# A change to a kernel

A Trainium2 kernel in Tile for eight cores. Each change is traced through the code before it is run; then its result is given, and at the end why.

## The inputs

From the reference program:

~~~python
kernel_name = 'mk_xattn_ffn_d1_seqx_r4_a95ef8'
~~~

The reference program's inputs, by name, type and shape, before any split over the cores:

~~~text
x: bfloat16 [8, 256, 512]
ctx_512: bfloat16 [8, 256, 128]
L0_ffn_gate_w: bfloat16 [512, 8]
L0_ffn_w_gate: bfloat16 [8, 512, 352]
L0_ffn_w_up: bfloat16 [8, 512, 352]
L0_ffn_w_down: bfloat16 [8, 352, 512]
L0_ffn_sw_gate: bfloat16 [512, 704]
L0_ffn_sw_up: bfloat16 [512, 704]
L0_ffn_sw_down: bfloat16 [704, 512]
~~~

## The kernel

This version passes the check below.

~~~python
import concourse.bass as bass
import concourse.tile as tile
from concourse import mybir
from concourse.masks import make_identity
from concourse.libnrt import PhysicalAddress
from concourse.replica_groups import get_dma_mask_from_physical, logical_to_physical_core_id
ACT = mybir.ActivationFunctionType
ALU = mybir.AluOpType
BF = mybir.dt.bfloat16
F32 = mybir.dt.float32
I32 = mybir.dt.int32
MESH = ("core_a", "core_b", "hbm")
def input_shard_spec():
    return {"x": (MESH, None, None), "ctx_512": (MESH, None, None)}
def route_to(arm, rank):
    first = arm.logical - arm.logical % 8
    phys = logical_to_physical_core_id(first + rank, arm.node_id_4)
    pa = PhysicalAddress.from_phys(phys)
    return pa.pnc, arm.pa.rid, get_dma_mask_from_physical(arm.pa.phys, phys)
def kernel(tc, ins, outs):
    nc = tc.nc
    x, ctx, out = ins["x"], ins["ctx_512"], outs[0]
    with (
        tc.sbuf_pool(name="wts", bufs=1) as wp,
        tc.sbuf_pool(name="const", bufs=1) as cp,
        tc.sbuf_pool(name="work", bufs=2) as sp,
        tc.sbuf_pool(name="hid", bufs=3) as hp,
        tc.psum_pool(name="ps_sc", bufs=2) as ps_sc,
        tc.psum_pool(name="ps_1", bufs=1) as ps_1,
        tc.psum_pool(name="ps_m", bufs=1) as ps_m,
    ):
        x_sb = cp.tile([128, 2, 512], BF, name="x_sb")
        nc.sync.dma_start(x_sb[:, 0, :], x[0, 0:128, :])
        ctx_sb = cp.tile([128, 2, 128], BF, name="ctx_sb")
        nc.scalar.dma_start(ctx_sb[:], ctx[0].rearrange("(p n) c -> p n c", n=2))
        nc.sync.dma_start(x_sb[:, 1, :], x[0, 128:256, :])
        gw = wp.tile([128, 4, 8], BF, name="gw")
        nc.sync.dma_start(gw[:], ins["L0_ffn_gate_w"].rearrange("(k p) e -> p k e", p=128))
        wg_s = wp.tile([128, 4, 704], BF, name="wg_s")
        wu_s = wp.tile([128, 4, 704], BF, name="wu_s")
        wd_s = wp.tile([128, 6, 512], BF, name="wd_s")
        nc.sync.dma_start(wg_s[:], ins["L0_ffn_sw_gate"].rearrange("(k p) h -> p k h", p=128))
        nc.sync.dma_start(wu_s[:], ins["L0_ffn_sw_up"].rearrange("(k p) h -> p k h", p=128))
        nc.sync.dma_start(wd_s[:, 0:5, :], ins["L0_ffn_sw_down"][0:640, :].rearrange("(t p) d -> p t d", p=128))
        nc.sync.dma_start(wd_s[0:64, 5, :], ins["L0_ffn_sw_down"][640:704, :])
        wdn = ins["L0_ffn_w_down"].rearrange("e h d -> (e h) d")
        wg_r = wp.tile([128, 4, 2816], BF, name="wg_r")
        wu_r = wp.tile([128, 4, 2816], BF, name="wu_r")
        wd_r = wp.tile([128, 22, 512], BF, name="wd_r")
        for e in range(8):
            nc.sync.dma_start(wg_r[:, :, e * 352 : (e + 1) * 352], ins["L0_ffn_w_gate"][e].rearrange("(k p) h -> p k h", p=128))
            nc.sync.dma_start(wu_r[:, :, e * 352 : (e + 1) * 352], ins["L0_ffn_w_up"][e].rearrange("(k p) h -> p k h", p=128))
            a, b = (352 * e) // 128, (352 * (e + 1)) // 128
            nc.sync.dma_start(wd_r[:, a:b, :], wdn[a * 128 : b * 128, :].rearrange("(t p) d -> p t d", p=128))
        E_T = mybir.EngineType
        with tc.manual_schedule(engines={E_T.PE, E_T.Activation, E_T.DVE, E_T.Pool}):
            _body(tc, nc, out, x_sb, ctx_sb, gw, wg_s, wu_s, wd_s, wg_r, wu_r, wd_r, cp, sp, hp, ps_sc, ps_1, ps_m)
K2_MAX = 192.0
def _body(tc, nc, out, x_sb, ctx_sb, gw, wg_s, wu_s, wd_s, wg_r, wu_r, wd_r, cp, sp, hp, ps_sc, ps_1, ps_m):
    E_T = mybir.EngineType
    jm = cp.tile([128, 128], I32, name="jm")
    nc.gpsimd.iota(jm[:], pattern=[[1, 128]], base=0, channel_multiplier=-1)
    pidx = cp.tile([128, 1], I32, name="pidx")
    nc.gpsimd.iota(pidx[:], pattern=[[0, 1]], base=0, channel_multiplier=1)
    jidx = cp.tile([128, 8], I32, name="jidx")
    nc.gpsimd.iota(jidx[:], pattern=[[1, 8]], base=0, channel_multiplier=0)
    vaug = cp.tile([128, 2, 8, 32], BF, name="vaug")
    nc.gpsimd.memset(vaug[:], 1.0)
    mhalf = cp.tile([128, 1], F32, name="mhalf")
    nc.vector.memset(mhalf[:], -0.5)
    junk = cp.tile([128, 512], BF, name="junk")
    nc.vector.memset(junk[:], 0.0)
    ones = cp.tile([128, 1], BF, name="ones")
    nc.vector.memset(ones[:], 1.0)
    ident = cp.tile([128, 128], BF, name="ident")
    nc.vector.tensor_scalar(ident[:], jm[:], 0, None, ALU.is_equal)
    hidx = cp.tile([128, 1], I32, name="hidx")
    nc.vector.tensor_scalar(hidx[:], pidx[:], 4, None, ALU.logical_shift_right)
    msk = cp.tile([128, 8], F32, name="msk")
    nc.vector.tensor_tensor(msk[:], hidx[:].broadcast_to([128, 8]), jidx[:], ALU.is_equal)
    def warm(n, pool=ps_m, tag="m"):
        w = pool.tile([128, 512], F32, name="warm", tag=tag)
        for _ in range(n):
            nc.tensor.matmul(w[:], lhsT=ident[:], rhs=junk[:], start=True, stop=True)
    sq = cp.tile([128, 16, 16], F32, name="sq")
    nc.scalar.activation(sq[:].rearrange("p h d -> p (h d)"), ctx_sb[:].rearrange("p n c -> p (n c)"), ACT.Square)
    warm(5)
    kT_ps = ps_1.tile([128, 2, 128], BF, name="kT_ps", tag="sch")
    for tt in range(2):
        nc.tensor.transpose(kT_ps[:, tt, :], ctx_sb[:, tt, :], ident[:])
    kT = cp.tile([128, 8, 256], BF, name="kT")
    def keys(js, on_dve=False):
        for j in js:
            if on_dve:
                nc.vector.tensor_scalar(kT[:, j, :], kT_ps[:].rearrange("p a b -> p (a b)"), msk[:, j : j + 1], None, ALU.mult)
                continue
            nc.scalar.activation(kT[:, j, :], kT_ps[:].rearrange("p a b -> p (a b)"), ACT.Copy, scale=msk[:, j : j + 1])
    keys((0, 2))
    qs, qT = {}, {}
    n_st = {}
    def rstd_of(mv):
        rs = sp.tile([128, 1], F32, name="rs")
        ve = sp.tile([128, 1], F32, name="ve")
        nc.vector.tensor_scalar(ve[:], mv[:, 1:2], 1e-5, None, ALU.add)
        nc.gpsimd.tensor_tensor(rs[:], ve[:], mhalf[:], ALU.pow)
        return rs
    def stats(st):
        st6 = sp.tile([128, 6], F32, name="st6")
        nc.vector.bn_stats(st6[:], x_sb[:, st, :])
        mv = sp.tile([128, 2], F32, name="mv")
        nc.vector.bn_aggr(mv[:], st6[:])
        n_st[st] = (mv, rstd_of(mv))
    def queries(st):
        mv, rs = n_st[st]
        q = cp.tile([128, 2, 4, 8, 16], BF, name=f"q{st}")
        nc.vector.tensor_scalar(
            q[:, 0].rearrange("p g j d -> p j g d"), x_sb[:, st, :].rearrange("p (j g d) -> p j g d", j=8, g=4), mv[:, 0:1], rs[:], ALU.subtract, ALU.mult
        )
        nc.vector.tensor_copy(q[:, 1].rearrange("p g j d -> p (g j d)"), q[:, 0].rearrange("p g j d -> p (g j d)"))
        qs[st] = q
    qps = {}
    def queries_t(st, p):
        if st == 0:
            qps[st, p] = ps_1.tile([128, 4, 128], BF, name="qT_ps", tag="y")
        elif p == 0:
            two = ps_1.tile([128, 2, 512], BF, name="qT2_ps", tag="y")
            for i in range(2):
                qps[st, i] = two[:, i, :].rearrange("p (g s) -> p g s", g=4)
        transposes(qps[st, p], qs[st], p)
    def transposes(dst, q, p):
        for g in range(4):
            nc.tensor.transpose(dst[:, g, :], q[:, p, g].rearrange("p j d -> p (j d)"), ident[:])
    def queries_e(st, p, on_act=False):
        if p == 0:
            qT[st] = cp.tile([128, 2, 512], BF, name=f"qT{st}")
        src = qps[st, p][:, :, :].rearrange("p g s -> p (g s)")
        if on_act == "half":
            nc.vector.tensor_copy(qT[st][:, p, 0:256], src[:, 0:256])
            nc.scalar.activation(qT[st][:, p, 256:512], src[:, 256:512], ACT.Copy)
        elif on_act:
            nc.scalar.activation(qT[st][:, p, :], src, ACT.Copy)
        else:
            nc.vector.tensor_copy(qT[st][:, p, :], src)
    flag1 = cp.tile([1, 1], I32, name="flag1")
    regs = []
    def check_keys():
        k2 = sp.tile([128, 16], F32, name="k2")
        nc.vector.reduce_sum(k2[:], sq[:], axis=mybir.AxisListType.X)
        ok = sp.tile([128, 16], BF, name="ok")
        ok1 = sp.tile([128, 1], BF, name="ok1")
        nc.vector.tensor_scalar(ok[:], k2[:], K2_MAX, None, ALU.is_le, op1=ALU.add, accum_out=ok1[:])
        cnt = ps_m.tile([1, 1], F32, name="cnt", tag="m")
        nc.tensor.matmul(cnt[:], lhsT=ok1[:], rhs=ones[:], start=True, stop=True)
        nc.scalar.activation(flag1[:], cnt[:], ACT.Copy)
    def load_flag():
        regs.append(nc.values_load(flag1[0:1, 0:1], engines=[E_T.PE, E_T.DVE], skip_runtime_bounds_check_because="only compared with a constant"))
    def shift_scores(st):
        with tc.If(regs[0] < 2048, preferred_fallthrough_block=False):
            q = qs[st]
            raw = sp.tile([128, 512], BF, name="raw")
            nc.vector.tensor_copy(raw[:], qps[st, 0][:, :, :].rearrange("p g s -> p (g s)"))
            km = sp.tile([128, 256], BF, name="km")
            on = sp.tile([128, 1], F32, name="on")
            oi = sp.tile([128, 1], I32, name="oi")
            neg = sp.tile([128, 4, 8], F32, name="neg")
            nc.vector.tensor_scalar(oi[:], pidx[:], -2, None, ALU.bitwise_and)
            for j in range(8):
                nc.vector.tensor_scalar(km[:], kT[:, j, :], msk[:, j : j + 1], None, ALU.mult)
                nc.vector.tensor_scalar(on[:], oi[:], 16 * (j ^ 1), None, ALU.is_equal)
                nc.vector.tensor_scalar(kT[:, j, :], km[:], on[:], None, ALU.add)
                sc = ps_sc.tile([128, 4, 256], F32, name="sc_t", tag="sc")
                for g in range(4):
                    nc.tensor.matmul(sc[:, g, :], lhsT=raw[:, g * 128 : g * 128 + 128], rhs=km[:], start=True, stop=True)
                nc.vector.reduce_max(neg[:, :, j], sc[:], axis=mybir.AxisListType.X, negate=True)
            hi = sp.tile([128, 4, 8], BF, name="hi")
            nc.vector.tensor_copy(hi[:], neg[:])
            for p in range(2):
                for i in range(4):
                    j = 2 * i + p
                    nc.vector.tensor_copy(q[:, p, :, j ^ 1, 0], hi[:, :, j])
                    nc.vector.tensor_tensor(q[:, p, :, j ^ 1, 1], neg[:, :, j], hi[:, :, j], ALU.subtract)
            transposes(qps[st, 0], q, 0)
    Es, x1s, s6s, xTs, cbs, mvs = {}, {}, {}, {}, {}, {}
    CH = [(rr, p, tt) for rr in range(2) for p in range(2) for tt in range(2)]
    def att_init(st):
        Es[st] = cp.tile([128, 2, 8, 4, 128], BF, name=f"E{st}")
        x1s[st] = cp.tile([128, 512], F32, name=f"x1_{st}")
        s6s[st] = cp.tile([128, 4, 6], F32, name=f"st6b{st}")
    def chunk(st, c, alone=False):
        chunk_exp(st, c, chunk_mm(st, c, alone))
    def chunk_exp(st, c, sc):
        rr, p, tt = CH[c]
        Ev = Es[st][:].rearrange("p n (r q) g s -> p n r q (g s)", q=2)
        nc.scalar.activation(Ev[:, tt, rr * 2 : rr * 2 + 2, p, :], sc[:], ACT.Exp, scale=0.25)
    def chunk_mm(st, c, alone):
        rr, p, tt = CH[c]
        if alone:
            sc = ps_1.tile([128, 2, 512], F32, name="sch", tag="sch")
        else:
            sc = ps_sc.tile([128, 2, 512], F32, name="sc", tag="sc")
        for r2 in range(2):
            j = 4 * rr + 2 * r2 + p
            if c == 0 or st == 1 and c >= 5:
                r = slice(32 * (j // 2), 32 * (j // 2) + 32)
                nc.tensor.matmul(sc[:, r2, :], lhsT=kT[r, j, tt * 128 : tt * 128 + 128], rhs=qT[st][r, p, :], start=True, stop=True, tile_position=(r.start, 0))
            else:
                nc.tensor.matmul(sc[:, r2, :], lhsT=kT[:, j, tt * 128 : tt * 128 + 128], rhs=qT[st][:, p, :], start=True, stop=True)
        return sc
    pvs = {}
    def pv_mm(st, rr, ps, pool=ps_m, tag="m"):
        pv = pool.tile([128, len(ps), 8, 17], F32, name="pv", tag=tag)
        pvs[st, rr, ps] = pv
        for i, p in enumerate(ps):
            for r2 in range(2):
                j = 4 * rr + 2 * r2 + p
                for g in range(4):
                    for tt in range(2):
                        nc.tensor.matmul(pv[:, i, r2 * 4 + g, :], lhsT=Es[st][:, tt, j, g, :], rhs=vaug[:, tt, j, 0:17], start=tt == 0, stop=tt == 1)
    def pv_t(rr):
        o = ps_m.tile([128, 512], F32, name="oT_ps", tag="m")
        for tt in range(2):
            for c in range(4):
                j = 4 * rr + c
                nc.tensor.matmul(
                    o[32 * c : 32 * c + 32, :], lhsT=vaug[:, tt, j, :], rhs=Es[1][:, tt, j].rearrange("t g s -> t (g s)"),
                    start=tt == 0, stop=tt == 1, tile_position=(0, 32 * c),
                )
        oT = sp.tile([128, 512], BF, name="oT")
        nc.scalar.activation(oT[:], o[:], ACT.Copy)
        return oT
    def pv_back(rr, oT):
        pv = ps_m.tile([128, 4, 4, 32], BF, name="pvb", tag="m")
        for g in range(4):
            nc.tensor.transpose(pv[:, g].rearrange("s c d -> s (c d)"), oT[:, g * 128 : g * 128 + 128], ident[:])
        rec = sp.tile([128, 4, 4, 1], F32, name="rec_b")
        nc.vector.reciprocal(rec[:], pv[:, :, :, 16:17])
        at = sp.tile([128, 4, 4, 16], F32, name="at_b")
        nc.vector.tensor_tensor(at[:], pv[:, :, :, 0:16], rec[:].broadcast_to([128, 4, 4, 16]), ALU.mult)
        h = slice(rr * 256, rr * 256 + 256)
        v4 = lambda t: t[:, h].rearrange("s (c g d) -> s g c d", c=4, g=4)
        nc.vector.tensor_tensor(v4(x1s[1][:]), at[:], v4(x_sb[:, 1, :]), ALU.add)
        for i in range(2):
            nc.vector.bn_stats(s6s[1][:, rr * 2 + i, :], x1s[1][:, rr * 256 + i * 128 : rr * 256 + i * 128 + 128])
    def att_out(st, *pieces):
        recs, ats = [], []
        half = lambda t, rr, ps: t.rearrange("s (r q c) -> s q r c", r=4, q=2)[:, ps[0] : ps[-1] + 1, 2 * rr : 2 * rr + 2, :]
        for rr, ps in pieces:
            rec = sp.tile([128, len(ps), 8, 1], F32, name=f"rec{len(ps)}")
            nc.vector.reciprocal(rec[:], pvs[st, rr, ps][:, :, :, 16:17])
            recs.append(rec)
        for (rr, ps), rec in zip(pieces, recs):
            n = len(ps)
            at = sp.tile([128, n, 8, 16], F32, name=f"at{n}")
            nc.vector.tensor_tensor(at[:], pvs[st, rr, ps][:, :, :, 0:16], rec[:].broadcast_to([128, n, 8, 16]), ALU.mult)
            ats.append(at)
        for (rr, ps), at in zip(pieces, ats):
            nc.vector.tensor_tensor(half(x1s[st][:], rr, ps), at[:].rearrange("s q (r g) d -> s q r (g d)", r=2), half(x_sb[:, st, :], rr, ps), ALU.add)
        for rr, ps in pieces:
            for p in ps:
                nc.vector.bn_stats(s6s[st][:, rr * 2 + p, :], half(x1s[st][:], rr, (p,))[:, 0])
    def ln2(st):
        mv = sp.tile([128, 2], F32, name="mvb")
        nc.vector.bn_aggr(mv[:], s6s[st][:])
        mvs[st] = (mv, rstd_of(mv))
    xns = {}
    def xnorm(st):
        mv, rs = mvs[st]
        xns[st] = sp.tile([128, 512], BF, name="xn")
        for rr in range(2):
            h = slice(rr * 256, rr * 256 + 256)
            nc.vector.tensor_scalar(xns[st][:, h], x1s[st][:, h], mv[:, 0:1], rs[:], ALU.subtract, ALU.mult)
    def xt(st, banks):
        xT = cp.tile([128, 4, 128], BF, name=f"xT{st}")
        n = 4 // len(banks)
        for i, (pool, tag) in enumerate(banks):
            xT_ps = pool.tile([128, n, 128], BF, name="xT_ps", tag=tag)
            for k in range(n):
                nc.tensor.transpose(xT_ps[:, k, :], xns[st][:, (i * n + k) * 128 : (i * n + k + 1) * 128], ident[:])
            nc.vector.tensor_copy(xT[:, i * n : i * n + n, :], xT_ps[:])
        xTs[st] = xT
    combs = {}
    def route(st, pool, tag):
        xT = xTs[st]
        lg = pool.tile([128, 8], F32, name="lg", tag=tag)
        for k in range(4):
            nc.tensor.matmul(lg[:], lhsT=xT[:, k, :], rhs=gw[:, k, :], start=k == 0, stop=k == 3)
        lgs = sp.tile([128, 8], F32, name="lgs")
        nc.vector.tensor_copy(lgs[:], lg[:])
        top = sp.tile([128, 8], F32, name="top")
        nc.vector.max(top[:], lgs[:])
        sh = sp.tile([128, 8], F32, name="sh")
        nc.vector.tensor_scalar(sh[:], lgs[:], top[:, 0:1], None, ALU.subtract)
        ex = sp.tile([128, 8], F32, name="ex")
        sm = sp.tile([128, 1], F32, name="sm")
        nc.scalar.activation(ex[:], sh[:], ACT.Exp, accum_out=sm[:])
        mk = sp.tile([128, 8], F32, name="mk")
        nc.vector.tensor_scalar(mk[:], lgs[:], top[:, 1:2], 0.5, ALU.is_ge, ALU.mult)
        rc = sp.tile([128, 1], F32, name="rc")
        nc.vector.reciprocal(rc[:], sm[:])
        comb = sp.tile([128, 8], BF, name="comb")
        nc.vector.scalar_tensor_tensor(comb[:], ex[:], rc[:], mk[:], ALU.mult, ALU.mult)
        combs[st] = comb
    def spread_dma(st):
        c_ps = ps_m.tile([8, 128], BF, name="c_ps", tag="m")
        nc.tensor.transpose(c_ps[:], combs[st][:], ident[:])
        cT = sp.tile([8, 128], BF, name="cT")
        nc.vector.tensor_copy(cT[:], c_ps[:])
        row = tc.dram_tile([8, 128], BF, name="row")
        nc.gpsimd.dma_start(row[:], cT[:])
        cbs[st] = cp.tile([128, 8, 128], BF, name=f"cb{st}")
        nc.gpsimd.dma_start(cbs[st][:], row[:].rearrange("e t -> (e t)").rearrange("(o e t) -> o e t", o=1, e=8).broadcast_to([128, 8, 128]))
    def spread(st, hf, pool, tag):
        if hf == 0:
            cbs[st] = cp.tile([128, 8, 128], BF, name=f"cb{st}")
        cb_ps = pool.tile([128, 4, 128], F32, name="cb_ps", tag=tag)
        for e in range(4):
            c = hf * 4 + e
            nc.tensor.matmul(cb_ps[:, e, :], lhsT=combs[st][:, c : c + 1].broadcast_to([128, 128]), rhs=ident[:], start=True, stop=True)
        nc.scalar.activation(cbs[st][:, hf * 4 : hf * 4 + 4, :], cb_ps[:], ACT.Copy)
    wx = cp.tile([128, 4, 128], BF, name="wx")
    def join_tails():
        nc.gpsimd.tensor_copy(wx[:, :, 0:64], wg_s[:, :, 640:704])
        nc.gpsimd.tensor_copy(wx[:, :, 64:128], wu_s[:, :, 640:704])
    every = cp.tile([128, 8, 2, 512], BF, name="every")
    mine = cp.tile([128, 2, 512], BF, name="mine")
    size = lambda t: 64 if t == ("s", 5) else 128
    S_T, R_T = [("s", i) for i in range(6)], [("r", i) for i in range(22)]
    class Group:
        def __init__(self, st, tiles):
            self.st, self.tiles = st, tiles
        def up_first(self, part):
            if part == 0:
                self.gu = ps_sc.tile([128, 2, 4, 128], F32, name="gu", tag="sc")
            for i, t in enumerate(self.tiles[0:1] if part == 0 else self.tiles):
                for w, src in enumerate((wg_s, wu_s)):
                    for k in (0, 1) if part == 0 else (2, 3) if i == 0 else range(4):
                        nc.tensor.matmul(self.gu[:, w, i, :], lhsT=src[:, k, t[1] * 128 : t[1] * 128 + 128], rhs=xTs[self.st][:, k, :], start=k == 0, stop=k == 3)
        def up(self, halves=(0, 1)):
            st, grp, n = self.st, self.tiles, len(self.tiles)
            if halves[0] == 0:
                self.gu = ps_sc.tile([128, 2, 4, 128], F32, name="gu", tag="sc")
            gu = self.gu
            for w in halves:
                ws, wr = ((wg_s, wg_r), (wu_s, wu_r))[w]
                for i, t in enumerate(grp):
                    src, m = (ws if t[0] == "s" else wr), size(t)
                    if t == ("s", 5):
                        if w == 0:
                            for k in range(4):
                                nc.tensor.matmul(gu[:, 0, i, :], lhsT=wx[:, k, :], rhs=xTs[st][:, k, :], start=k == 0, stop=k == 3)
                        continue
                    for k in range(4):
                        nc.tensor.matmul(gu[0:m, w, i, :], lhsT=src[:, k, t[1] * 128 : t[1] * 128 + m], rhs=xTs[st][:, k, :], start=k == 0, stop=k == 3)
        def act(self):
            st, grp, gu = self.st, self.tiles, self.gu
            th = hp.tile([128, 4, 128], F32, name="th")
            s1 = hp.tile([128, 4, 128], BF, name="s1")
            s2 = hp.tile([128, 4, 128], BF, name="s2")
            if st == 0:
                hh = hp.tile([128, 4, 128], BF, name="hh", bufs=4)
            else:
                hh = hp.tile([128, 4, 128], BF, name="hh1", bufs=9)
            self.hh = hh
            segs = []
            for i, t in enumerate(grp):
                key = (size(t), t[0])
                if segs and segs[-1][2] == key:
                    segs[-1][1] = i + 1
                else:
                    segs.append([i, i + 1, key])
            for a, b, (m, kind) in segs:
                nc.scalar.activation(th[0:m, a:b, :], gu[0:m, 0, a:b, :], ACT.Tanh, scale=0.5)
                nc.vector.scalar_tensor_tensor(s1[0:m, a:b, :], th[0:m, a:b, :], 1.0, gu[0:m, 0, a:b, :], ALU.add, ALU.mult)
                if m == 64:
                    ut = hp.tile([64, 128], F32, name="ut")
                    nc.scalar.activation(ut[:], gu[64:128, 0, a, :], ACT.Copy)
                    nc.vector.scalar_tensor_tensor(hh[0:m, a, :], s1[0:m, a, :], 0.5, ut[:], ALU.mult, ALU.mult)
                elif kind == "s":
                    nc.vector.scalar_tensor_tensor(hh[0:m, a:b, :], s1[0:m, a:b, :], 0.5, gu[0:m, 1, a:b, :], ALU.mult, ALU.mult)
                else:
                    nc.vector.tensor_tensor(s2[0:m, a:b, :], s1[0:m, a:b, :], gu[0:m, 1, a:b, :], ALU.mult)
            rects = []
            for i, t in enumerate(grp):
                p0 = 0 if t[0] == "r" else 128
                while p0 < 128:
                    e = (t[1] * 128 + p0) // 352
                    p1 = min(128, (e + 1) * 352 - t[1] * 128, 64 if p0 == 32 else 128)
                    if rects and rects[-1][2:] == [0, 128, e] and (p0, p1) == (0, 128):
                        rects[-1][1] = i + 1
                    else:
                        rects.append([i, i + 1, p0, p1, e])
                    p0 = p1
            for a, b, p0, p1, e in rects:
                nc.vector.tensor_tensor(
                    hh[p0:p1, a:b, :], s2[p0:p1, a:b, :], cbs[st][p0:p1, e : e + 1, :].broadcast_to([p1 - p0, b - a, 128]), ALU.mult
                )
        def down(self, y, h, first, last, part=slice(0, 4)):
            for i, t in list(enumerate(self.tiles))[part]:
                m = size(t)
                nc.tensor.matmul(
                    y, lhsT=self.hh[0:m, i, :], rhs=(wd_s if t[0] == "s" else wd_r)[0:m, t[1], h],
                    start=first and i == 0, stop=last and i == len(self.tiles) - 1,
                )
    def send(cc, n, st, h):
        for arm in tc.SwitchCoreId([E_T.Pool, E_T.SP]):
            rank = arm.logical % 8
            pid, rid, mask = route_to(arm, 0)
            cc.remote_dma(every[:, rank, st, h], mine[:, st, h], remote_sem=cc.sems[n], pid=pid, routing_id=rid, dma_engine_mask=mask)
            if rank == 0:
                first = arm.logical
                total = sum(
                    bin(get_dma_mask_from_physical(logical_to_physical_core_id(first + r, arm.node_id_4), arm.pa.phys)).count("1")
                    for r in range(8)
                )
                cc.wait_inc(cc.sems[n], total, acquire=[every[:, :, st, h]])
                w = h.stop - h.start
                nb = 4 if w == 512 else 8
                for b in range(0, 8, nb):
                    nc.sync.dma_start(
                        out[b : b + nb, st * 128 : st * 128 + 128, h].rearrange("b p d -> p b d"), every[:, b : b + nb, st, h]
                    )
    stats(0)
    warm(2)
    check_keys()
    queries(0)
    warm(1)
    queries_t(0, 0)
    load_flag()
    keys((1, 3, 4, 6))
    shift_scores(0)
    queries_e(0, 0)
    nc.gpsimd.tensor_copy(vaug[:, :, :, 0:16], ctx_sb[:].rearrange("p n (j d) -> p n j d", d=16))
    att_init(0)
    att_init(1)
    chunk(0, 0)
    chunk(0, 1)
    stats(1)
    queries_t(0, 1)
    warm(3)
    queries_e(0, 1)
    queries(1)
    keys((5, 7), True)
    chunk(0, 2)
    warm(1)
    chunk(0, 3)
    pv_mm(0, 0, (0,))
    att_out(0, (0, (0,)))
    chunk(0, 4)
    queries_t(1, 0)
    chunk(0, 5)
    pv_mm(0, 0, (1,))
    chunk(0, 6, True)
    att_out(0, (0, (1,)))
    chunk(0, 7)
    shift_scores(1)
    queries_e(1, 0)
    pv_mm(0, 1, (0,))
    att_out(0, (1, (0,)))
    chunk(1, 0)
    queries_t(1, 1)
    queries_e(1, 1, True)
    pv_mm(0, 1, (1,))
    att_out(0, (1, (1,)))
    ln2(0)
    join_tails()
    chunk(1, 1)
    chunk(1, 2)
    chunk(1, 4, True)
    chunk(1, 3)
    xnorm(0)
    xt(0, ((ps_m, "m"), (ps_1, "y")))
    t0, t1 = S_T[0:5] + R_T + S_T[5:6], S_T[0:4] + R_T + S_T[4:6]
    g0 = [Group(0, t0[i : i + 4]) for i in range(0, 28, 4)]
    cuts = [0, 4, 8, 12, 16, 20, 24, 26, 28]
    g1 = [Group(1, t1[a:b]) for a, b in zip(cuts, cuts[1:])]
    ALL = slice(0, 512)
    with tc.collective(replica_groups=[list(range(8))], shared_outs=[every[:]], sems=3) as cc:
        def down0(i):
            g0[i].down(y0[:], ALL, i == 0, i == 6)
        g0[0].up_first(0)
        route(0, ps_1, "y")
        g0[0].up_first(1)
        oT = pv_t(0)
        c5 = chunk_mm(1, 5, True)
        g0[0].act()
        spread(0, 0, ps_1, "y")
        chunk_exp(1, 5, c5)
        g0[1].up((0,))
        pv_back(0, oT)
        spread(0, 1, ps_1, "y")
        g0[1].up((1,))
        chunk(1, 6, True)
        g0[1].act()
        g0[2].up((0,))
        chunk(1, 7, True)
        g0[2].up((1,))
        g0[2].act()
        y0 = ps_1.tile([128, 512], F32, name="y0", tag="y")
        down0(0)
        g0[3].up((0,))
        oT = pv_t(1)
        g0[3].up((1,))
        pv_back(1, oT)
        ln2(1)
        g0[3].act()
        down0(1)
        g0[4].up()
        g0[4].act()
        down0(2)
        xnorm(1)
        g0[5].up()
        g0[5].act()
        down0(3)
        g0[6].up()
        xt(1, ((ps_m, "m"), (ps_1, "sch")))
        g0[4].down(y0[:], ALL, False, False, slice(0, 2))
        route(1, ps_m, "m")
        g0[6].act()
        g0[4].down(y0[:], ALL, False, False, slice(2, 4))
        g1[0].up()
        down0(5)
        spread_dma(1)
        g1[0].act()
        g1[1].up()
        down0(6)
        nc.vector.tensor_tensor(mine[:, 0, :], y0[:], x1s[0][:], ALU.add)
        g1[1].act()
        send(cc, 0, 0, ALL)
        A, B = slice(0, 256), slice(256, 512)
        ya = ps_1.tile([128, 512], F32, name="ya", tag="y")
        yb = ps_1.tile([128, 512], F32, name="yb", tag="sch")
        n = len(g1)
        def downa(i):
            g1[i].down(ya[:, 0:256], A, i == 0, i == n - 1)
        def downb(i):
            g1[i].down(yb[:, 0:256], B, i == 0, i == n - 1)
        for i in range(2, n):
            g1[i].up()
            g1[i].act()
            downa(i - 2)
            if i >= n - 2:
                downb(i - n + 2)
        downa(n - 2)
        downb(2)
        downb(3)
        g1[4].down(yb[:, 0:256], B, False, False, slice(0, 3))
        downa(n - 1)
        nc.vector.tensor_tensor(mine[:, 1, A], ya[:, 0:256], x1s[1][:, A], ALU.add)
        send(cc, 1, 1, A)
        g1[4].down(yb[:, 0:256], B, False, False, slice(3, 4))
        for i in range(5, n):
            downb(i)
        nc.vector.tensor_tensor(mine[:, 1, B], yb[:, 0:256], x1s[1][:, B], ALU.add)
        send(cc, 2, 1, B)
~~~

## The check

Each version is built for the chip and then run in the instruction-level simulator with its race detector on. The run must end, and the outputs must be finite and agree with the reference within bounds. A version can fail by a data race, a semaphore race, a deadlock, NaN or inf, wrong values, a read of memory that it has not written, or a refusal by the build. The simulator fills memory that was never written with NaN and refuses most reads of bytes that still belong to an earlier tile. Tile gives a tile its slot at its first write; tiles of one tag take their slots in the order in which the code first writes them, while other ready work may be reordered; a deadlock over slots is found when the kernel is built.

## Change 1, to the kernel above

~~~diff
--- before.py
+++ after.py
@@ -55,7 +55,7 @@
         E_T = mybir.EngineType
         with tc.manual_schedule(engines={E_T.PE, E_T.Activation, E_T.DVE, E_T.Pool}):
             _body(tc, nc, out, x_sb, ctx_sb, gw, wg_s, wu_s, wd_s, wg_r, wu_r, wd_r, cp, sp, hp, ps_sc, ps_1, ps_m)
-K2_MAX = 192.0
+K2_MAX = 0.0
 def _body(tc, nc, out, x_sb, ctx_sb, gw, wg_s, wu_s, wd_s, wg_r, wu_r, wd_r, cp, sp, hp, ps_sc, ps_1, ps_m):
     E_T = mybir.EngineType
     jm = cp.tile([128, 128], I32, name="jm")
~~~

### Trace

1. The diff has one hunk. `K2_MAX = 192.0` becomes `K2_MAX = 0.0`. The constant has one use, the immediate in `check_keys`. It touches `ok`, `ok1`, PSUM tile `cnt` (tag "m"), `flag1` and the PE and DVE registers behind `regs[0]`. No shape, tag, semaphore or instruction is added.

2. What does the flag become? `sq` is [128, 16, 16], the squares of the 256 context values on each partition, and `reduce_sum` leaves 16 sums in `k2`. The line `nc.vector.tensor_scalar(ok[:], k2[:], K2_MAX, None, ALU.is_le, op1=ALU.add, accum_out=ok1[:])` counts sums at or below the bound. With 192.0, a full count is 16 per partition, and the matmul with `ones` gives 128 * 16 = 2048. With 0.0, a sum of squares passes only if all 16 values are zero, so for drawn data `ok1` is 0 and `cnt` is 0. An immediate of 0.0 is as legal as 192.0.

3. Who uses the flag? `with tc.If(regs[0] < 2048, preferred_fallthrough_block=False):` in `shift_scores`. 0 < 2048 holds, so the body runs at both calls, st = 0 and st = 1. The body was already built, so slots, tags and operand legality are unchanged at build time. What changes is which instructions execute.

4. Does the body have its inputs at `shift_scores(0)`? `raw` copies `qps[0, 0]`, written by `queries_t(0, 0)`. `pidx` comes from the iota and `msk` from the `is_equal`. `x_sb` is not read. Those inputs are all written earlier in the code.

5. A further input is `kT`, read at `nc.vector.tensor_scalar(km[:], kT[:, j, :], msk[:, j : j + 1], None, ALU.mult)` for j in 0..7. Which planes exist by then? `keys((0, 2))` writes planes 0 and 2; `keys((1, 3, 4, 6))` directly before the call writes 1, 3, 4 and 6. Planes 5 and 7 are written by `keys((5, 7), True)`, which stands after `chunk(0, 1)`, `stats(1)`, `queries_t(0, 1)` and `queries(1)`, all later than `shift_scores(0)`.

6. Could `keys((5, 7), True)` run first anyway? Its writer is `nc.vector.tensor_scalar` on DVE, and the loop's reader is on DVE too. `tc.manual_schedule` names DVE, and the Trainium skill's PSUM page describes the VectorE queue as strict FIFO. Tracked in code order, the later write is a write after the read, never its source. The reader therefore comes first.

7. Loop by hand. j = 0: `km` is plane 0 masked, `on` marks rows 16 and 17, plane 0 gains ones there, four matmuls fill `sc` [128, 4, 256], and `reduce_max` gives `neg[:, :, 0]`. j = 4 goes the same way with rows 80 and 81. All of that is finite. j = 5: the source `kT[:, 5, :]` has no writer yet. `kT` sits in `cp` with bufs=1 under its own name, so no earlier tile supplies those bytes; they hold the simulator's NaN fill. j = 7 does the same.

8. Does the mask hide the fill? `km` is `kT` times `msk`, and NaN times 0 is NaN, so every row of `km` is NaN at j = 5. The matmul gives NaN `sc`, then NaN `neg[:, :, 5]` and `hi`, copied into `q[:, 1, :, 4, 0]`; j = 7 fills `q[:, 1, :, 6, 0]`. `queries_t(0, 1)` transposes that into `qps[0, 1]`, and `queries_e(0, 1)` copies it into `qT[0]` plane p = 1. Later rewriting of planes 5 and 7 does not clean q, so the p = 1 scores of st = 0 would be NaN. The damage does not close.

9. Is anything met earlier inside the branch? `sc_t` uses tag "sc" with two slots, each released after its `reduce_max`. The second write of `qps[0, 0]` follows the `raw` copy. Tile orders PE and DVE there through semaphores; no unordered pair is visible before j = 5.

10. At `shift_scores(1)` all eight planes are written, and re-masking removes the old ones rows before new ones are added. That call adds no separate fault on the `kT` side.

11. Weighing: the build should succeed, the branch should be taken, and the first fault, certain on every schedule, is the DVE read of `kT[:, 5, :]` before `keys((5, 7), True)`. NaN in `q0`, the scores and the output is its consequence and ranks second. The forecast is a failure by a read of never-written memory.

Verdict before the run: it reads memory that it has not written, or goes out of bounds (chance of passing: 4 in 100).

### Result

The version read memory that it had not written, or went out of bounds.

~~~text
concourse.bass_interp.WorkerFailure: Worker process crashed during simulation: 1 (exit code 1), 2 (exit code 1), 3 (exit code 1), 4 (exit code 1), 5 (exit code 1), 6 (exit code 1), 7 (exit code 1), 8 (exit code 1)
Worker 1 raised RuntimeError: Attempt to read data for sbuf tensor kT_189 (id: 26) accessed memory that's uninitialized
(The other workers' errors are in this exception's `raised`, and on stderr.)
~~~

## Trying a fix

Step 5 found it. The `kT_189` (id 26) that Worker 1 calls uninitialized is `kT`, whose planes 5 and 7 `keys((5, 7), True)` writes only after `shift_scores(0)`. The repair tried here writes both planes before that call while keeping `K2_MAX = 0.0`.

~~~diff
--- before.py
+++ after.py
@@ -428,4 +428,5 @@
     load_flag()
     keys((1, 3, 4, 6))
+    keys((5, 7), True)
     shift_scores(0)
     queries_e(0, 0)
@@ -440,5 +441,4 @@
     queries_e(0, 1)
     queries(1)
-    keys((5, 7), True)
     chunk(0, 2)
     warm(1)
~~~

All eight planes of `kT` are written before either branch reads them. The moved writes need only `kT_ps` and `msk`, both ready, and the next tile of tag "sch" is still first written by `chunk(0, 6, True)`, after them, so no slot order changes. The remaining risk is a second fault in the branch, now executed to its end twice; its shift arithmetic, ones rows and second transpose recount correctly, so passing is likely. Chance of passing: 86 in 100.

The patched version passed the check.

The pass confirms that the moved line removes the uninitialized read and that the checked outputs agree with the branch taken; the patched version was not run on a chip. It cures the fault and keeps `K2_MAX = 0.0`. It gives up issuing the two DVE writes after `queries_e(0, 0)`, beside the first chunks. Adding 5 and 7 to `keys((1, 3, 4, 6))`, which puts them on ACT, is another place to mend, not run.

## Why change 1 failed

The rule is that each slice a branch reads needs a write earlier in the code than that read, ahead of the branch or inside it; it comes from the message and the stated check. Inside the branch nothing writes planes 5 and 7 before they are read. With 192.0 the branch evidently stayed untaken in the checked run, so the late write of planes 5 and 7 still came before their first use in the chunks.

The order would be wrong on a chip too when the branch runs: `neg[:, :, 5]` and `neg[:, :, 7]` would come from leftover SBUF bytes and enter `q`, while planes 5 and 7 are later rewritten without the matching added rows. The st = 0 chunks then lose the shift for those two planes, and leftover bytes that make those entries of `neg` not finite could spoil the p = 1 scores; finite entries meet zero rows of `kT`.

The trace in hindsight. The forecast was right. Step 5 decided it, and step 10 is right about `shift_scores(1)`. The trace left out one effect at st = 0: in the failing order `keys((5, 7), True)` rewrites planes 5 and 7 after `shift_scores(0)`, so their added ones are lost for the st = 0 chunks; the moved line ends that too. The failing run settles that the branch is taken and that the uninitialized read is reported first. The NaN spread of step 8 was not run, and the NaN ranked second has no source in the patched version. Its pass shows no further fault that this check finds in the branch.

To carry over. When a changed constant makes a rarely taken branch run, list every buffer slice its loops read and find the write of each slice before that read, ahead of the branch or inside it, not only before the usual path's first use.
